# A change to a kernel

A Trainium2 kernel in raw Bass. Each change is traced through the code before it is run; then its result is given, and at the end why.

## The inputs

From the reference program:

~~~python
kernel_name = 'mk_vit_tower_postln_d1_tok_img1024_r4_6b3ebd'
~~~

The reference program's inputs, by name, type and shape:

~~~text
x: float32 [16, 3, 96, 96]
L0_tok_W_lin: float32 [256, 768]
L0_tok_b_lin: float32 [256]
L0_tok_class_token: float32 [1, 1, 256]
L0_tok_position_embeddings: float32 [1, 37, 256]
L0_attn_Wq: float32 [256, 1024]
L0_attn_Wk: float32 [256, 1024]
L0_attn_Wv: float32 [256, 512]
L0_attn_Wa: float32 [256, 8]
L0_attn_Wb: float32 [256, 8]
L0_attn_Wg: float32 [256, 512]
L0_attn_Wo: float32 [512, 256]
L0_attn_A_log: float32 [8]
L0_attn_dt_bias: float32 [8]
L0_attn_conv_q: float32 [1024, 4]
L0_attn_conv_k: float32 [1024, 4]
L0_attn_conv_v: float32 [512, 4]
L0_attn_o_norm_w: float32 [64]
L0_ffn_weight_q: int8 [256, 256]
L0_ffn_weight_scale: float32 [256]
L0_ffn_bias: float32 [256]
~~~

## The kernel

This version passes the check below. Parts that the changes do not touch are left out, as marked.

~~~python
from contextlib import ExitStack
import numpy as np
import concourse.bass as bass
from concourse import mybir
F32 = mybir.dt.float32
BF16 = mybir.dt.bfloat16
I8 = mybir.dt.int8
I32 = mybir.dt.int32
ALU = mybir.AluOpType
ACT = mybir.ActivationFunctionType
AX = mybir.AxisListType
P = 128
NSEQ, T, TP = 16, 37, 40
NT = NSEQ * TP
SPT = 3
TT = SPT * TP
NTILE = -(-NSEQ // SPT)
NTP = NTILE * TT
D = 256
DC = D // P
NF = 6
NPATCH = T - 1
H, KD, VD = 8, 128, 64
NPAIR = H // 2
KS = 4
BL = 10
NB = TP // BL
HSEQ = NSEQ // 2
HTOK = HSEQ * T
HALF = SPT * TT
EPS_NORM2 = 1e-12
EPS_RMS = 1e-5
EPS_LN = 1e-5
EPS_Q = 1e-6
MAGIC = 12582912.0
NR = (BL - 1) * (BL - 1)
TRI = 2 * BL
C_ID = 0
C_IDB = C_ID + P
C_ME = C_IDB + NT
C_MD = C_ME + NT
C_BO = C_MD + NT
C_LOC = C_BO + TT
C_TI = C_LOC + BL
C_END = C_TI + 2 * NTILE * BL
PART = 32
KPART = 2 * PART + H
def tiles_of(half):
    return [(n, min(TT, NT - n * TT), (n - half * SPT) * TT) for n in range(half * SPT, (half + 1) * SPT)]
ZEROED = 1 + 2 * 5 + 2 + 4 + 4
def first(pair):
    return isinstance(pair, int) and pair == 0
def rows_of(n):
    return min(TT, NT - n * TT)
def vit_layer(nc, xT, wlin, wq, wk, wv, wg, wab, wo, pos, vecs, taps, adt, onw, consts, sels, wffn, fvec, out):
    with ExitStack() as ctx:
        def sb(name, shape, dt=F32):
            return ctx.enter_context(nc.sbuf_tensor(name, shape, dt))
        def bank(name, dt=F32):
            return ctx.enter_context(nc.psum_tensor(name, [P, 2048 // mybir.dt.size(dt)], dt))
        def sem(name):
            return ctx.enter_context(nc.semaphore(name))
# ... lines 63 to 66 left out
        vec_sb = sb("vec_sb", [P, 2, DC])
        tap_sb = sb("tap_sb", [P, NPAIR * 5 * KS])
        wab_sb = sb("wab_sb", [P, DC, 2 * H])
        adt_sb = sb("adt_sb", [H, 2])
# ... lines 71 to 73 left out
        wv_sb = sb("wv_sb", [P, DC, 2 * VD])
        wg_sb = sb("wg_sb", [P, NPAIR * DC * 2 * VD])
        wo_sb = sb("wo_sb", [P, NPAIR, D])
        wf8 = sb("wf8", [P, DC * D // 4], I32)
        wf = sb("wf", [P, DC, D], BF16)
# ... lines 79 to 95 left out
        XPW = KS - 1 + NT
# ... lines 97 to 105 left out
        cs = sb("cs", [TT, 2 * NTILE])
        eq = sb("eq", [TT, NPAIR * 2 * NTILE])
        kn = sb("kn", [TT, 2 * NTILE])
        half_c = sb("half_c", [TT, 2 * NTILE])
# ... lines 110 to 114 left out
        EM = [EMs[:, h, :, :] for h in range(2)]
# ... lines 116 to 124 left out
        ZP = [ZPs[:, h, :, :, :] for h in range(2)]
        R = sb("R", [TT, NTILE, 2, VD])
# ... lines 127 to 133 left out
        OT = sb("OT", [P, NPAIR * NT])
# ... lines 135 to 137 left out
        def tiles_in(flat, j=0):
            return flat[0:TT, j * NTILE * D:(j + 1) * NTILE * D].rearrange("p (n d) -> p n d", d=D)
# ... lines 140 to 167 left out
        PA = [bank("PA0"), bank("PA1")]
        PS = [bank("PS0"), bank("PS1")]
        PR = ctx.enter_context(nc.psum_tensor("PR", [P, 2, 512], F32))
        PRF = PR[:, :, :].rearrange("p b n -> p (b n)")
        PQ = NTILE * NR
        PYV = ctx.enter_context(nc.psum_tensor("PYV", [P, 2, 512], F32))
        PY = [PYV[:, 0, :], PYV[:, 1, :]]
        PX = [PA[0], PA[1], PS[0], PS[1]]
        PSB = [PR[:, n, :].bitcast(BF16) for n in range(2)]
# ... lines 177 to 195 left out
        proj_done = sem("proj_done")
        xp_copied = sem("xp_copied")
        conv0_made = [sem(f"conv0_made{c}") for c in range(5)]
        conv_tap = [sem(f"conv_tap{c}") for c in range(5)]
        silu_done = [sem(f"silu_done{c}") for c in range(5)]
# ... lines 201 to 252 left out
        def _(sp):
# ... lines 254 to 257 left out
            sp.dma_start(wg_sb[:, :], wg).then_inc(wg_loaded, 16)
            with sp.Fori(1, NPAIR) as q:
                sp.wait_ge(proj_done, q * 10 - 10 + 4)
                sp.dma_start(wk_sb[:, :, :], wk[bass.ds(q, 1)].rearrange("a p c n -> (a p) c n")).then_inc(wk_loaded, 16)
# ... lines 262 to 271 left out
        def _(gp):
# ... lines 273 to 287 left out
            def off_diagonal(h, v):
                gp.wait_ge(scores_read, v * 8 + 2 * h + 2)
                gp.tensor_tensor(EM[h][:, 0, 0:NT], Xf[h][:, :], mask_e, ALU.mult).then_inc(et_made, 1)
            def k_norm(v):
                gp.wait_ge(blk_step, v * 6 + 3)
                gp.tensor_tensor(kn[:, :], n2[:, :], half_c[:, :], ALU.pow).then_inc(kn_made, 1)
            def o_scale(h, u):
                gp.wait_ge(o_step, u * 4 + 2 * h + 2)
                gp.tensor_tensor(onrm[h][:, :], omean[h][:, :], mhalf_c[:, 0:NTILE], ALU.pow).then_inc(onrm_made, 1)
                gp.wait_ge(onrm_made, u * 2 + h + 1)
                gp.wait_ge(og_made, u * 2 + h + 1)
                gp.tensor_tensor(ogn[:, :, h, :], og[h][:, :, :],
                                 onrm[h][:, :].unsqueeze(2).broadcast_to([TT, NTILE, VD]),
                                 ALU.mult).then_inc(ogn_made, 1)
            def body(u, v):
                if v is not None:
                    off_diagonal(0, v)
                    off_diagonal(1, v)
                    k_norm(v)
                if u is not None:
                    o_scale(0, u)
                    o_scale(1, u)
            body(None, 0)
            with gp.Fori(0, NPAIR - 1) as p:
                body(p, p + 1)
            body(NPAIR - 1, None)
            gp.wait_ge(tail_loaded, 16 * 4)
            for n in range(NTILE + 2):
# ... lines 316 to 330 left out
        def _(act):
# ... lines 332 to 343 left out
            act.dma_start(onw_sb[:, :], onw).then_inc(tail_loaded, 16)
            def copy_xp(c, half, w):
                act.wait_ge(proj_done, w * 10 + 2 * c + half + 1)
                if not first(w):
                    act.wait_ge(conv_tap[c], w * 3)
                dst = xp[c][:, KS - 1:XPW].rearrange("p (n t) -> p n t", t=TP)
                act.activation(dst[:, half * HSEQ:(half + 1) * HSEQ, 0:T],
                               PA[half][:, 0:HTOK].rearrange("p (n t) -> p n t", t=T),
                               ACT.Copy).then_inc(xp_copied, 1)
            def tap0(c, w):
                act.wait_ge(xp_copied, w * 10 + 2 * c + 2)
                if not first(w):
                    act.wait_ge(silu_done[c], w)
                act.activation(conv[c][:, 0:NT], xp[c][:, 0:NT], ACT.Copy,
                               scale=tap_sb[:, bass.ds(w * (5 * KS) + c * KS, 1)]).then_inc(conv0_made[c], 1)
            def silu(c, w):
                act.wait_ge(conv_tap[c], w * 3 + 3)
                if not first(w):
                    if c < 4:
                        act.wait_ge(scores_done, w * 8 - 2 + 2 * (c % 2))
                    else:
                        act.wait_ge(vtrans_done, w * 2)
                act.activation(kqv[c][:, 0:NT], conv[c][:, 0:NT], ACT.Silu).then_inc(silu_done[c], 1)
            def square_q(h, v):
                act.wait_ge(silu_done[2 + h], v + 1)
                if not first(v):
                    act.wait_ge(qnorm_done, v)
                act.activation(qsq[h][:, 0:NT], qT[h][:, 0:NT], ACT.Square).then_inc(sq_done, 1)
            def gate_half(half, u):
                act.wait_ge(gate_done, u * 2 + half + 1)
                act.activation(gate[:, half * SPT:(half + 1) * SPT, :],
                               PA[half][0:TT, 0:SPT * 2 * VD].rearrange("p (n v) -> p n v", v=2 * VD),
                               ACT.Silu).then_inc(gate_silu, 1)
            def copy_zp(h, j, u):
                act.wait_ge(zp_done, u * 6 + 3 * h + j + 1)
                act.activation(ZP[h][:, 2 * j:2 * j + 2, :, :].rearrange("p n m t -> p (n m t)"),
                               PS[(3 * h + j) % 2][0:TT, 0:4 * TT], ACT.Copy).then_inc(zp_copied, 1)
            def square_o(h, u):
                act.wait_ge(solve_done, u * 8 + 6 + h + 1)
                act.activation(osq[h][:, :, :].rearrange("p n v -> p (n v)"), PY[h][0:TT, 0:NTILE * VD],
                               ACT.Square).then_inc(osq_done, 1)
            def copy_ot(half, u):
                act.wait_ge(otrans_done, u * 2 + half + 1)
                n = HALF if half == 0 else NT - HALF
                act.activation(OT[:, bass.ds(u * NT + half * HALF, n)], PA[half][:, 0:n],
                               ACT.Copy).then_inc(ot_copied, 1)
            act.wait_ge(small_loaded, 16 * 5)
            act.activation(expA[:, :], adt_sb[:, 0:1], ACT.Exp).then_inc(alpha_act, 1)
            act.wait_ge(zeroed, ZEROED)
            copy_xp(0, 0, 0)
            copy_xp(0, 1, 0)
            tap0(0, 0)
            act.wait_ge(alphaz_done, 2)
            for j in range(2):
                act.activation(zabs[:, j * NT // 2:(j + 1) * NT // 2], PY[j][0:H, 0:NT // 2], ACT.Abs,
                               bias=adt_sb[:, 1:2]).then_inc(alpha_act, 1)
            act.wait_ge(beta_done, 1)
            act.activation(ebeta[:, :], PRF[0:TT, 0:NTILE * H], ACT.Exp, scale=-1.0).then_inc(beta_act, 1)
            act.wait_ge(alpha_act, 3)
            act.activation(zexp[:, :], zabs[:, :], ACT.Exp, scale=-1.0).then_inc(alpha_act, 1)
            act.wait_ge(alpha_act, 4)
            act.activation(zln[:, :], zexp[:, :], ACT.Ln, bias=1.0).then_inc(alpha_act, 1)
            copy_xp(1, 0, 0)
            copy_xp(1, 1, 0)
            tap0(1, 0)
            act.wait_ge(alpha_dve, 4)
            act.activation(alpha[:, :], zsp, ACT.Exp, scale=negA[:, 0:1]).then_inc(alpha_act, 1)
            copy_xp(2, 0, 0)
            copy_xp(2, 1, 0)
            tap0(2, 0)
            copy_xp(3, 0, 0)
            copy_xp(3, 1, 0)
            tap0(3, 0)
            copy_xp(4, 0, 0)
            copy_xp(4, 1, 0)
            tap0(4, 0)
            silu(0, 0)
            silu(1, 0)
            def body(u, v, w):
                U, V, W = u is not None, v is not None, w is not None
                if W: copy_xp(0, 0, w)
                if U: copy_zp(0, 0, u)
                if U: copy_zp(0, 1, u)
                if W: copy_xp(0, 1, w)
                if U: copy_zp(0, 2, u)
                if U: copy_zp(1, 0, u)
                if V: silu(2, v)
                if U: copy_zp(1, 1, u)
                if U: copy_zp(1, 2, u)
                if V: square_q(0, v)
                if W: tap0(0, w)
                if V: silu(3, v)
                if W: copy_xp(1, 0, w)
                if V: square_q(1, v)
                if W: copy_xp(1, 1, w)
                if V: silu(4, v)
                if W: tap0(1, w)
                if W: copy_xp(2, 0, w)
                if U: square_o(0, u)
                if W: copy_xp(2, 1, w)
                if W: tap0(2, w)
                if U: square_o(1, u)
                if U: gate_half(0, u)
                if U: gate_half(1, u)
                if W: silu(0, w)
                if W: copy_xp(3, 0, w)
                if W: copy_xp(3, 1, w)
                if W: tap0(3, w)
                if W: silu(1, w)
                if U: copy_ot(0, u)
                if U: copy_ot(1, u)
                if W: copy_xp(4, 0, w)
                if W: copy_xp(4, 1, w)
                if W: tap0(4, w)
            body(None, 0, 1)
            with act.Fori(0, NPAIR - 2) as p:
                body(p, p + 1, p + 2)
            body(NPAIR - 2, NPAIR - 1, None)
            body(NPAIR - 1, None, None)
            for n in range(NTILE + 3):
                if n < NTILE:
                    r = rows_of(n)
                    act.wait_ge(ln1_step, 3 * n + 3)
                    act.wait_ge(nm1_made, n + 1)
                    act.activation(h1[0:r, n, :], PX[n % 4][0:r, 0:D], ACT.Identity, bias=nm1[0:r, n:n + 1],
                                   scale=rs1[0:r, n:n + 1]).then_inc(h1_made, 1)
                if 1 <= n <= NTILE:
                    m = n - 1
                    r = rows_of(m)
                    act.wait_ge(q_step, 3 * m + 3)
                    act.activation(hr[0:r, m, :], h1[0:r, m, :], ACT.Copy, bias=MAGIC, scale=rqs[0:r, m:m + 1]).then_inc(hr_made, 1)
                    act.wait_ge(hr_made, m + 1)
                    act.activation(hq[0:r, m, :], hr[0:r, m, :], ACT.Copy, bias=-MAGIC).then_inc(hq_made, 1)
                if n >= 3:
                    m = n - 3
                    r = rows_of(m)
                    act.wait_ge(nmr_made, m + 1)
                    act.activation(res[0:r, m, :], x2[0:r, m, :], ACT.Identity, bias=nmr[0:r, m:m + 1],
                                   scale=rs2[0:r, m:m + 1]).then_inc(res_made, 1)
        @block.vector
        def _(dve):
            dve.wait_ge(small_loaded, 16 * 5)
            for m in range(DC):
                dve.tensor_scalar(posb[:, m, :], pos_sb[:, m, 1:T], vec_sb[:, 0, m:m + 1], None, ALU.add).then_inc(h_step, 1)
            dve.tensor_tensor(clsp[:, :], vec_sb[:, 1, :], pos_sb[:, :, 0], ALU.add).then_inc(h_step, 1)
            dve.wait_ge(zeroed, ZEROED)
            dve.wait_ge(h_step, 3)
            hv = hT[:, :, 0:NT].rearrange("p c (n t) -> p c n t", t=TP)
            for m in range(DC):
                dve.tensor_copy(hv[:, m, :, 0], clsp[:, m:m + 1].broadcast_to([P, NSEQ])).then_inc(h_step, 1)
            dve.wait_ge(sel_loaded, 16)
            dve.tensor_copy(sel[:, :], sel32[:, :]).then_inc(parts_step, 1)
            dve.wait_ge(patch_done, 1)
            for m in range(DC):
                for half in range(2):
                    src = (PA, PS)[m][half][:, 0:HSEQ * NPATCH].rearrange("p (n t) -> p n t", t=NPATCH)
                    dve.tensor_tensor(hv[:, m, half * HSEQ:(half + 1) * HSEQ, 1:T], src,
                                      posb[:, m:m + 1, :].broadcast_to([P, HSEQ, NPATCH]),
                                      ALU.add).then_inc(h_step, 1)
            def tap(c, j, w):
                if j == 1:
                    dve.wait_ge(conv0_made[c], w + 1)
                else:
                    dve.wait_ge(conv_tap[c], w * 3 + j - 1)
                dve.scalar_tensor_tensor(conv[c][:, 0:NT], xp[c][:, j:j + NT],
                                         tap_sb[:, bass.ds(w * (5 * KS) + c * KS + j, 1)],
                                         conv[c][:, 0:NT], ALU.mult, ALU.add).then_inc(conv_tap[c], 1)
            def taps(c, w):
                for j in range(1, KS):
                    tap(c, j, w)
            dve.wait_ge(alpha_act, 1)
            dve.tensor_scalar(negA[:, :], expA[:, :], -1.0, None, ALU.mult).then_inc(alpha_dve, 1)
            dve.wait_ge(alpha_act, 3)
            for j in range(2):
                dve.tensor_scalar(zpos[:, j * NT // 2:(j + 1) * NT // 2], PY[j][0:H, 0:NT // 2],
                                  adt_sb[:, 1:2], 0.0, ALU.add, ALU.max).then_inc(alpha_dve, 1)
            dve.wait_ge(beta_act, 1)
            dve.tensor_scalar(ebeta1[:, :], ebeta[:, :], 1.0, None, ALU.add).then_inc(beta_dve, 1)
            dve.wait_ge(beta_dve, 1)
            dve.reciprocal(rbeta[:, :], ebeta1[:, :]).then_inc(beta_dve, 1)
            dve.wait_ge(beta_dve, 2)
            dve.tensor_scalar(beta[:, :, :].rearrange("p n h -> p (n h)"), rbeta[:, :], 2.0, None, ALU.mult).then_inc(beta_dve, 1)
            taps(0, 0)
            dve.wait_ge(alpha_act, 5)
            dve.wait_ge(alpha_dve, 3)
            dve.tensor_tensor(zsp, zln, zpos, ALU.add).then_inc(alpha_dve, 1)
            taps(1, 0)
            dve.wait_ge(alpha_act, 6)
            dve.memset(alpha[:, :].rearrange("p (n t) -> p n t", t=TP)[:, :, 0], 0.0).then_inc(alpha_dve, 1)
            dve.wait_ge(alpha_dve, 5)
            dve.tensor_copy(parts[0:H, :], alpha[:, :]).then_inc(parts_step, 1)
            dve.wait_ge(parts_step, 2)
            dve.tensor_tensor(rest[0][:, :], alpha[:, :], parts[0:H, :], ALU.subtract).then_inc(parts_step, 1)
            dve.wait_ge(parts_step, 3)
            dve.tensor_copy(mid[:, :], rest[0][:, :]).then_inc(parts_step, 1)
# ... lines 539 to 544 left out
            def scan(h, v):
                dve.wait_ge(spread_a_done, v * 2 + h + 1)
                if not first(v):
                    dve.wait_ge(scores_read, v * 8)
                dve.tensor_tensor_scan(dec[h][:, :], PRF[0:TT, 0:NT], idb, 0.0,
                                       ALU.mult, ALU.add).then_inc(decay_scanned, 1)
            def a_half(h, half, v):
                n = HALF if half == 0 else NT - HALF
                k = 2 * h + half
                dve.wait_ge(decay_scanned, v * 2 + h + 1)
                dve.wait_ge(scores_done, v * 8 + k + 1)
                dve.tensor_tensor(Xf[h][:, half * HALF:half * HALF + n], PS[k % 2][0:TT, 0:n],
                                  dec[h][:, half * HALF:half * HALF + n], ALU.mult).then_inc(scores_read, 1)
            def own_block(h, v):
                dve.wait_ge(scores_read, v * 8 + 2 * h + 2)
                dve.tensor_tensor(Xd[h][:, 0:NT], Xf[h][:, :], mask_d, ALU.mult).then_inc(xd_made, 1)
            def gather(h, v):
                dve.wait_ge(xd_made, v * 2 + h + 1)
                dve.tensor_reduce(xg[:, h, :, :], Xd[h][:, :].rearrange("p (n b m) -> p n m b", b=SPT * NB, m=BL),
                                  AX.X, ALU.add).then_inc(xg_made, 1)
            def m_half(h, half, v):
                n = HALF if half == 0 else NT - HALF
                k = 4 + 2 * h + half
                dve.wait_ge(scores_done, v * 8 + k + 1)
                dve.tensor_tensor(EM[h][:, 1, half * HALF:half * HALF + n], PS[k % 2][0:TT, 0:n],
                                  dec[h][:, half * HALF:half * HALF + n], ALU.mult).then_inc(scores_read, 1)
            def block_scales(v):
# ... lines 572 to 585 left out
                dve.tensor_tensor(xgc[:, :, :, :].rearrange("p h n m -> p (h n) m"),
                                  xg[:, :, :, :].rearrange("p h n m -> p (h n) m"),
                                  cs[:, :].unsqueeze(2).broadcast_to([TT, 2 * NTILE, BL]), ALU.mult).then_inc(blk_step, 1)
            def q_norm(v):
                dve.wait_ge(qnorm_done, v + 1)
                dve.tensor_scalar(eq[:, bass.ds(v * (2 * NTILE), 2 * NTILE)], PR[0:TT, 1, PQ:PQ + 2 * NTILE],
                                  EPS_NORM2, EPS_RMS, ALU.max, ALU.mult).then_inc(eq_made, 1)
            def spread(h, v):
                dve.wait_ge(blk_step, v * 6 + 6)
                dve.tensor_tensor(spr[h][:, :].rearrange("p (n m u) -> p n m u", m=BL - 1, u=BL - 1),
                                  xgc[:, h, :, 1:BL].unsqueeze(3).broadcast_to([TT, NTILE, BL - 1, BL - 1]),
                                  place[:, 0:BL - 1].unsqueeze(1).unsqueeze(1).broadcast_to([TT, NTILE, BL - 1, BL - 1]),
                                  ALU.mult).then_inc(spread_made, 1)
            def sub_start(v):
                if not first(v):
                    dve.wait_ge(t0_made, v * 2)
                dve.tensor_copy(tri[:, :, :, :].rearrange("p h n u -> p (h n u)"), tri_init).then_inc(tri_step, 1)
            def sub_product(m, v):
                entries = PR[0:TT, :, 0:NTILE * NR].rearrange("p h (n m u) -> p h n m u", m=BL - 1, u=BL - 1)[:, :, :, m - 1, 0:m]
                dve.wait_ge(rep_done, v * 2 + 2)
                dve.wait_ge(tri_step, v * TRI + 2 * (BL - m) - 1)
                dve.tensor_tensor(tmp[:, :, :, 0:m], entries, tri[:, :, :, m:m + 1].broadcast_to([TT, 2, NTILE, m]),
                                  ALU.mult).then_inc(tri_step, 1)
            def sub_difference(m, v):
                dve.wait_ge(tri_step, v * TRI + 2 * (BL - m))
                dve.tensor_tensor(tri[:, :, :, 0:m], tri[:, :, :, 0:m], tmp[:, :, :, 0:m], ALU.subtract).then_inc(tri_step, 1)
            def sub_end(v):
                dve.wait_ge(tri_step, v * TRI + TRI - 1)
                dve.tensor_tensor(tric[:, :, :, :].rearrange("p h n u -> p (h n) u"),
                                  tri[:, :, :, :].rearrange("p h n u -> p (h n) u"),
                                  cs[:, :].unsqueeze(2).broadcast_to([TT, 2 * NTILE, BL]), ALU.mult).then_inc(tri_step, 1)
            def expand(h, v):
                if h == 0:
                    dve.wait_ge(tri_step, v * TRI + TRI)
                dve.tensor_tensor(T0[h][:, :].rearrange("p (n b u) -> p n b u", b=SPT * NB, u=BL),
                                  tric[:, h, :, :].unsqueeze(2).broadcast_to([TT, NTILE, SPT * NB, BL]),
                                  block_ones.rearrange("p (b u) -> p b u", u=BL).unsqueeze(1).broadcast_to(
                                      [TT, NTILE, SPT * NB, BL]), ALU.mult).then_inc(t0_made, 1)
            def rhs(half, v):
                if half == 0:
                    dve.wait_ge(kn_made, v + 1)
                    if not first(v):
                        dve.wait_ge(y_made, v * 6)
                dve.wait_ge(vtrans_done, v * 2 + half + 1)
                for h in range(2):
                    src = PA[half][0:TT, 0:SPT * 2 * VD].rearrange("p (n h v) -> p n h v", h=2, v=VD)[:, :, h, :]
                    dve.tensor_tensor(R[:, half * SPT:(half + 1) * SPT, h, :], src,
                                      kn[:, h * NTILE + half * SPT:h * NTILE + (half + 1) * SPT].unsqueeze(2)
                                      .broadcast_to([TT, SPT, VD]), ALU.mult).then_inc(r_made, 1)
            def y_round(h, j, u):
                dve.wait_ge(solve_done, u * 8 + 2 * j + h + 1)
                dve.tensor_tensor(y[h][:, :, :], R[:, :, h, :],
                                  PY[h][0:TT, 0:NTILE * VD].rearrange("p (n v) -> p n v", v=VD),
                                  ALU.subtract).then_inc(y_made, 1)
            def o_gate(h, u):
                dve.wait_ge(osq_done, u * 2 + h + 1)
                dve.wait_ge(gate_silu, u * 2 + 2)
                dve.tensor_tensor(og[h][:, :, :], PY[h][0:TT, 0:NTILE * VD].rearrange("p (n v) -> p n v", v=VD),
                                  gate[:, :, h * VD:(h + 1) * VD], ALU.mult).then_inc(og_made, 1)
            def o_norm(h, u):
                dve.wait_ge(osq_done, u * 2 + h + 1)
                dve.tensor_reduce(osum[h][:, :], osq[h][:, :, :], AX.X, ALU.add).then_inc(o_step, 1)
                dve.wait_ge(o_step, u * 4 + 2 * h + 1)
                dve.scalar_tensor_tensor(omean[h][:, :], osum[h][:, :], 1.0 / VD,
                                         eq[:, bass.ds(u * (2 * NTILE) + h * NTILE, NTILE)],
                                         ALU.mult, ALU.add).then_inc(o_step, 1)
            dve.wait_ge(cst_loaded, 16)
            def body(u, v, w):
                U, V, W = u is not None, v is not None, w is not None
                if V: scan(0, v)
                if V: tap(3, 1, v)
                if V: scan(1, v)
                if V: tap(4, 1, v)
                if V: tap(3, 2, v)
                if V: tap(4, 2, v)
                if V: tap(3, 3, v)
                if U: y_round(0, 0, u)
                if V: tap(4, 3, v)
                if V: a_half(0, 0, v)
                if V: a_half(0, 1, v)
                if U: y_round(1, 0, u)
                if V: own_block(0, v)
                if V: a_half(1, 0, v)
                if V: a_half(1, 1, v)
                if U: y_round(0, 1, u)
                if V: gather(0, v)
                if V: own_block(1, v)
                if U: y_round(1, 1, u)
                if V: m_half(0, 0, v)
                if V: m_half(0, 1, v)
                if V: gather(1, v)
                if U: y_round(0, 2, u)
                if V: block_scales(v)
                if U: y_round(1, 2, u)
                if V: m_half(1, 0, v)
                if V: spread(0, v)
                if V: m_half(1, 1, v)
                if V: spread(1, v)
                if V: q_norm(v)
                if V: sub_start(v)
                if W: taps(0, w)
                if V: rhs(0, v)
                if V: rhs(1, v)
                for m in range(BL - 1, 0, -1):
                    if V: sub_product(m, v)
                    if W and m % 3 == 0: tap(1, 4 - m // 3, w)
                    if V: sub_difference(m, v)
                    if U and m == 8: o_norm(0, u)
                    if U and m == 6: o_gate(0, u)
                    if U and m == 5: o_norm(1, u)
                    if U and m == 4: o_gate(1, u)
                if V: sub_end(v)
                if W: tap(2, 1, w)
                if V: expand(0, v)
                if W: tap(2, 2, w)
                if V: expand(1, v)
                if W: tap(2, 3, w)
            body(None, 0, 1)
            with dve.Fori(0, NPAIR - 2) as p:
                body(p, p + 1, p + 2)
            body(NPAIR - 2, NPAIR - 1, None)
            dve.wait_ge(tail_loaded, 16 * 4)
            dve.tensor_scalar(wo_sb[:, :, :], wo_sb[:, :, :], onw_sb[:, 0:1], None, ALU.mult).then_inc(wo_ready, 1)
            dve.tensor_copy(wf[:, :, :].rearrange("p c n -> p (c n)"), wf8[:, :].bitcast(I8)).then_inc(wo_ready, 1)
            dve.tensor_copy(idb16[:, :], ident).then_inc(wo_ready, 1)
            body(NPAIR - 1, None, None)
            def stats(n):
                r = rows_of(n)
                dve.wait_ge(x1_done, n + 1)
                dve.bn_stats(st1[0:r, n, :], PX[n % 4][0:r, 0:D]).then_inc(ln1_step, 1)
                dve.wait_ge(ln1_step, 3 * n + 1)
                dve.bn_aggr(mv1[0:r, n, :], st1[0:r, n, :]).then_inc(ln1_step, 1)
                dve.wait_ge(ln1_step, 3 * n + 2)
                dve.tensor_scalar(ve[0:r, 0, n:n + 1], mv1[0:r, n, 1:2], EPS_LN, None, ALU.add).then_inc(ln1_step, 1)
            def centre(n, mv, rs, nm, made, done):
                r = rows_of(n)
                dve.wait_ge(made, n + 1)
                dve.scalar_tensor_tensor(nm[0:r, n:n + 1], mv[0:r, n, 0:1], -1.0, rs[0:r, n:n + 1],
                                         ALU.mult, ALU.mult).then_inc(done, 1)
            def q_scale(n):
                r = rows_of(n)
                dve.wait_ge(h1_made, n + 1)
                dve.tensor_reduce(amax[0:r, n:n + 1], h1[0:r, n, :], AX.X, ALU.max, apply_absolute_value=True).then_inc(q_step, 1)
                dve.wait_ge(q_step, 3 * n + 1)
                dve.tensor_scalar(qs[0:r, n:n + 1], amax[0:r, n:n + 1], EPS_Q, 1.0 / 127.0, ALU.max, ALU.mult).then_inc(q_step, 1)
                dve.wait_ge(q_step, 3 * n + 2)
                dve.reciprocal(rqs[0:r, n:n + 1], qs[0:r, n:n + 1]).then_inc(q_step, 1)
            def clip(n):
                r = rows_of(n)
                dve.wait_ge(qT_done, n + 1)
                dve.tensor_scalar(hqT[:, n, :, 0:r], PSB[n % 2][:, 0:DC * TT].rearrange("p (c t) -> p c t", c=DC)[:, :, 0:r],
                                  -128.0, 127.0, ALU.max, ALU.min).then_inc(hqT_made, 1)
            def ln2(n):
                r = rows_of(n)
                dve.wait_ge(ffn_done, n + 1)
                dve.scalar_tensor_tensor(f2[0:r, n, :], PY[n % 2][0:r, 0:D], qs[0:r, n:n + 1], fv_sb[0:r, 0, :],
                                         ALU.mult, ALU.mult).then_inc(ffn_step, 1)
                dve.wait_ge(ffn_step, 2 * n + 1)
                dve.wait_ge(h1b_made, n + 1)
                dve.tensor_tensor(x2[0:r, n, :], f2[0:r, n, :], h1b[0:r, n, :], ALU.add).then_inc(ffn_step, 1)
                dve.wait_ge(ffn_step, 2 * n + 2)
                dve.bn_stats(st2[0:r, n, :], x2[0:r, n, :]).then_inc(ln2_step, 1)
                dve.wait_ge(ln2_step, 3 * n + 1)
                dve.bn_aggr(mv2[0:r, n, :], st2[0:r, n, :]).then_inc(ln2_step, 1)
                dve.wait_ge(ln2_step, 3 * n + 2)
                dve.tensor_scalar(ve[0:r, 1, n:n + 1], mv2[0:r, n, 1:2], EPS_LN, None, ALU.add).then_inc(ln2_step, 1)
            for n in range(NTILE + 4):
                if n < NTILE:
                    stats(n)
                if 1 <= n <= NTILE:
                    centre(n - 1, mv1, rs1, nm1, rs1_made, nm1_made)
                if 2 <= n <= NTILE + 1:
                    clip(n - 2)
                if 1 <= n <= NTILE:
                    q_scale(n - 1)
                if 2 <= n <= NTILE + 1:
                    ln2(n - 2)
                if 3 <= n <= NTILE + 2:
                    centre(n - 3, mv2, rs2, nmr, rs2_made, nmr_made)
        @block.tensor
        def _(pe):
            for j in range(NF):
                pe.wait_ge(patch_loaded[j], 32)
                for m in range(DC):
                    for half in range(2):
                        n = HSEQ * NPATCH
                        mm = pe.matmul((PA, PS)[m][half][:, 0:n], wlin_sb[:, j, m * P:(m + 1) * P],
                                       x_sb[:, j, half * n:(half + 1) * n], start=(j == 0), stop=(j == NF - 1))
            mm.then_inc(patch_done, 1)
            w_of = ((wk_sb, 0), (wk_sb, 1), (wq_sb, 0), (wq_sb, 1), (wv_sb, 0))
            landed = (wk_loaded, wk_loaded, wq_loaded, wq_loaded, wv_loaded)
            read = [None, None]
            def take(half, sem, value):
                if read[half] is not None:
                    pe.wait_ge(*read[half])
                read[half] = (sem, value)
            def project(c, half, w):
                if half == 0:
                    pe.wait_ge(landed[c], w * 16 + 16)
                wt, h = w_of[c]
                take(half, xp_copied, w * 10 + 2 * c + half + 1)
                for k in range(DC):
                    mm = pe.matmul(PA[half][:, 0:HTOK], wt[:, k, h * KD:(h + 1) * KD],
                                   hT[:, k, 0:NT].rearrange("p (n t) -> p n t", t=TP)[:, half * HSEQ:(half + 1) * HSEQ, 0:T],
                                   start=(k == 0), stop=(k == DC - 1))
                mm.then_inc(proj_done, 1)
            def gates(half, u):
                take(half, gate_silu, u * 2 + half + 1)
                for i, (n, _, _) in enumerate(tiles_of(half)):
                    for k in range(DC):
                        mm = pe.matmul(PA[half][0:TT, i * 2 * VD:(i + 1) * 2 * VD], hT[:, k, n * TT:(n + 1) * TT],
                                       wg_sb[:, bass.ds((u * DC + k) * (2 * VD), 2 * VD)], start=(k == 0), stop=(k == DC - 1))
                mm.then_inc(gate_done, 1)
            pe.wait_ge(small_loaded, 16 * 5)
            pe.wait_ge(h_step, 9)
            project(0, 0, 0)
            project(0, 1, 0)
            for j in range(2):
                for c in range(DC):
# ... lines 805 to 812 left out
            for c in range(1, 5):
                project(c, 0, 0)
                project(c, 1, 0)
            pe.wait_ge(cst_loaded, 16)
            pe.wait_ge(beta_act, 1)
            pe.wait_ge(wg_loaded, 16)
            pe.wait_ge(parts_step, 7)
            def spread_alpha(h, v):
                if h == 0:
                    if not first(v):
                        pe.wait_ge(tri_step, v * TRI)
                else:
                    pe.wait_ge(decay_scanned, v * 2 + 1)
                for a, b in ((0, 512), (512, NT)):
                    mm = pe.matmul(PRF[0:TT, a:b], sel[:, bass.ds((v * 2 + h) * TT, TT)], parts[:, a:b], start=True, stop=True)
                mm.then_inc(spread_a_done, 1)
            def q_norm(v):
                pe.wait_ge(sq_done, v * 2 + 2)
                pe.wait_ge(decay_scanned, v * 2 + 2)
                for h in range(2):
                    for n in range(NTILE):
                        k = PQ + h * NTILE + n
                        mm = pe.matmul(PR[0:TT, 1, k:k + 1], qsq[h][:, n * TT:(n + 1) * TT], ones[:, :], start=True, stop=True)
                mm.then_inc(qnorm_done, 1)
            def v_trans(half, v):
                pe.wait_ge(silu_done[4], v + 1)
                take(half, r_made, v * 4 + 2 * half + 2)
                for i, (n, _, _) in enumerate(tiles_of(half)):
                    mm = pe.transpose(PA[half][0:TT, i * P:(i + 1) * P], vT[:, n * TT:(n + 1) * TT], ident)
                mm.then_inc(vtrans_done, 1)
            def scores(k, v, u):
                q, h, half = k // 4, (k // 2) % 2, k % 2
                if k >= 2:
                    pe.wait_ge(scores_read, v * 8 + k - 1)
                elif u is not None:
                    pe.wait_ge(zp_copied, u * 6 + 5 + k)
                if half == 0:
                    pe.wait_ge(silu_done[2 * q + h], v + 1)
                    if q:
                        pe.wait_ge(silu_done[h], v + 1)
                for n, cols, off in tiles_of(half):
                    mm = pe.matmul(PS[k % 2][0:TT, off:off + cols], kT[h][:, n * TT:(n + 1) * TT],
                                   (kT, qT)[q][h][:, n * TT:n * TT + cols], start=True, stop=True)
                mm.then_inc(scores_done, 1)
            def replicate(h, v):
                pe.wait_ge(spread_made, v * 2 + h + 1)
                if h == 1:
                    pe.wait_ge(eq_made, v + 1)
                pe.matmul(PR[0:TT, h, 0:NTILE * NR], block_ones, spr[h][:, :], start=True, stop=True).then_inc(rep_done, 1)
            def zp(h, j, u):
                i = 3 * h + j
                if j == 0:
                    pe.wait_ge(t0_made, u * 2 + h + 1)
                    pe.wait_ge(et_made, u * 2 + h + 1)
                if i < 2:
                    pe.wait_ge(scores_read, u * 8 + 8)
                else:
                    pe.wait_ge(zp_copied, u * 6 + i - 1)
                for n in (2 * j, 2 * j + 1):
                    mm = pe.matmul(PS[i % 2][0:TT, (n % 2) * 2 * TT:(n % 2 + 1) * 2 * TT], T0[h][:, n * TT:(n + 1) * TT],
                                   EM[h][:, :, n * TT:(n + 1) * TT], start=True, stop=True)
                mm.then_inc(zp_done, 1)
            def solve(h, j, u):
                if j == 0:
                    pe.wait_ge(zp_copied, u * 6 + 3 * h + 3)
                    pe.wait_ge(r_made, u * 4 + 4)
                else:
                    pe.wait_ge(y_made, u * 6 + 2 * (j - 1) + h + 1)
                for n in range(NTILE):
                    mm = pe.matmul(PY[h][0:TT, n * VD:(n + 1) * VD], ZP[h][:, n, 1 if j == NB - 1 else 0, :],
                                   y[h][:, n, :] if j else R[:, n, h, :], start=True, stop=True)
                mm.then_inc(solve_done, 1)
            def o_trans(half, u):
                pe.wait_ge(ogn_made, u * 2 + 2)
                take(half, ot_copied, u * 2 + half + 1)
                for n, cols, off in tiles_of(half):
                    mm = pe.transpose(PA[half][:, off:off + cols],
                                      ogn[0:cols, n, :, :].rearrange("p h v -> p (h v)"), cst[0:cols, C_ID:C_ID + cols])
                mm.then_inc(otrans_done, 1)
            def body(u, v, w):
                U, V, W = u is not None, v is not None, w is not None
                if V: spread_alpha(0, v)
                if W: project(0, 0, w)
                if U: zp(0, 0, u)
                if V: spread_alpha(1, v)
                if U: zp(0, 1, u)
                if W: project(0, 1, w)
                if U: zp(0, 2, u)
                if U: zp(1, 0, u)
                if U: solve(0, 0, u)
                if U: zp(1, 1, u)
                if U: zp(1, 2, u)
                if W: project(1, 0, w)
                if V: scores(0, v, u)
                if V: scores(1, v, u)
                if U: solve(1, 0, u)
                if V: scores(2, v, u)
                if U: solve(0, 1, u)
                if V: scores(3, v, u)
                if W: project(1, 1, w)
                if U: solve(1, 1, u)
                if V: scores(4, v, u)
                if V: scores(5, v, u)
                if U: solve(0, 2, u)
                if W: project(2, 0, w)
                if V: scores(6, v, u)
                if U: solve(1, 2, u)
                if V: scores(7, v, u)
                if V: q_norm(v)
                if U: solve(0, 3, u)
                if W: project(2, 1, w)
                if U: solve(1, 3, u)
                if V: replicate(0, v)
                if V: replicate(1, v)
                if U: gates(0, u)
                if V: v_trans(0, v)
                if U: gates(1, u)
                if V: v_trans(1, v)
                if W: project(3, 0, w)
                if W: project(3, 1, w)
                if U: o_trans(0, u)
                if U: o_trans(1, u)
                if W: project(4, 0, w)
                if W: project(4, 1, w)
            body(None, 0, 1)
            with pe.Fori(0, NPAIR - 2) as p:
                read[:] = [(xp_copied, p * 10 + 19), (xp_copied, p * 10 + 20)]
                body(p, p + 1, p + 2)
            read[:] = [(xp_copied, NPAIR * 10 - 1), (xp_copied, NPAIR * 10)]
            body(NPAIR - 2, NPAIR - 1, None)
            body(NPAIR - 1, None, None)
            pe.wait_ge(wo_ready, 3)
            pe.wait_ge(ot_copied, 2 * NPAIR)
            def attn_out(n):
                r = rows_of(n)
                if n >= 4:
                    pe.wait_ge(h1_made, n - 3)
                for k in range(NPAIR):
                    pe.matmul(PX[n % 4][0:r, 0:D], OT[:, k * NT + n * TT:k * NT + n * TT + r], wo_sb[:, k, :],
                              start=(k == 0), stop=False)
                for c in range(DC):
                    mm = pe.matmul(PX[n % 4][0:r, c * P:(c + 1) * P], hT[:, c, n * TT:n * TT + r], ident,
                                   start=False, stop=(c == DC - 1))
                mm.then_inc(x1_done, 1)
            def q_trans(n):
                r = rows_of(n)
                pe.wait_ge(hq_made, n + 1)
                if n >= 2:
                    pe.wait_ge(hqT_made, n - 1)
                for c in range(DC):
                    mm = pe.transpose(PSB[n % 2][:, c * TT:c * TT + r], hq[0:r, n, c * P:(c + 1) * P], idb16[0:r, 0:r])
                mm.then_inc(qT_done, 1)
            def ffn(n):
                r = rows_of(n)
                pe.wait_ge(hqT_made, n + 1)
                if n >= 2:
                    pe.wait_ge(ffn_step, 2 * (n - 2) + 1)
                for c in range(DC):
                    mm = pe.matmul(PY[n % 2][0:r, 0:D], hqT[:, n, c, 0:r], wf[:, c, :], start=(c == 0), stop=(c == DC - 1))
                mm.then_inc(ffn_done, 1)
            for n in range(4):
                attn_out(n)
            for n in range(NTILE):
                q_trans(n)
                if n + 4 < NTILE:
                    attn_out(n + 4)
                ffn(n)
def constants():
    c = np.zeros((P, C_END), np.float32)
    r = np.arange(TT)
    blk, loc = r // BL, r % BL
    own = blk[:, None] == blk[None]
    c[:, C_ID:C_ID + P] = np.eye(P)
    c[0:TT, C_IDB:C_IDB + NT] = np.tile(np.eye(TT), (1, NTILE))[:, 0:NT]
    c[0:TT, C_ME:C_ME + NT] = np.tile(~own, (1, NTILE))[:, 0:NT]
    c[0:TT, C_MD:C_MD + NT] = np.tile(own, (1, NTILE))[:, 0:NT]
    c[0:TT, C_BO:C_BO + TT] = own
    c[0:TT, C_LOC:C_LOC + BL] = loc[:, None] == np.arange(BL)[None]
    c[0:TT, C_TI:C_TI + 2 * NTILE * BL] = np.tile(loc[:, None] == np.arange(BL)[None], (1, 2 * NTILE))
    return c
def selectors():
    c = np.zeros((KPART, H * TT), np.float32)
    for j in range(3):
        c[j * PART:j * PART + H] = np.repeat(np.eye(H), TT, axis=1)
    return c
def by_pair(w, width):
    return w.reshape(DC, P, NPAIR, width).transpose(2, 1, 0, 3)
def kernel(**inputs):
    import concourse.bacc as bacc
    from concourse.bass_utils import run_bass_kernel_spmd as run
    a = {k: np.asarray(v) for k, v in inputs.items()}
    g = lambda n: a["L0_" + n]
    x = a["x"].reshape(NSEQ, 3, 6, 16, 6, 16).transpose(1, 3, 5, 0, 2, 4).reshape(NF, P, NSEQ * NPATCH)
    wlin = g("tok_W_lin").T.reshape(NF, P, D)
    pos = g("tok_position_embeddings")[0].T.reshape(DC, P, T).transpose(1, 0, 2)
    vecs = np.stack([g("tok_b_lin").reshape(DC, P).T, g("tok_class_token").reshape(DC, P).T], 1)
    ck = g("attn_conv_k").reshape(NPAIR, 2, KD, KS)
    cq = g("attn_conv_q").reshape(NPAIR, 2, KD, KS)
    cv = g("attn_conv_v").reshape(NPAIR, 2 * VD, KS)
    taps = np.stack([ck[:, 0], ck[:, 1], cq[:, 0], cq[:, 1], cv], 1)
    wab = np.concatenate([g("attn_Wa"), g("attn_Wb")], 1).reshape(DC, P, 2 * H).transpose(1, 0, 2)
    arrays = {
        "xT": x, "wlin": wlin,
        "wq": by_pair(g("attn_Wq"), 2 * KD), "wk": by_pair(g("attn_Wk"), 2 * KD),
        "wv": by_pair(g("attn_Wv"), 2 * VD), "wg": by_pair(g("attn_Wg"), 2 * VD).transpose(1, 0, 2, 3).reshape(P, -1), "wab": wab,
        "wo": g("attn_Wo").reshape(NPAIR, P, D).transpose(1, 0, 2), "pos": pos, "vecs": vecs,
        "taps": taps.transpose(2, 0, 1, 3).reshape(P, -1),
        "adt": np.stack([g("attn_A_log"), g("attn_dt_bias")], 1),
        "onw": np.concatenate([g("attn_o_norm_w")] * 2).reshape(P, 1),
# ... lines 1022 to 1027 left out
    args = [nc.dram_tensor(k, v.shape, mybir.dt.from_np(v.dtype), kind="ExternalInput").ap() for k, v in arrays.items()]
    out = nc.dram_tensor("out_slots", (NT, D), F32, kind="ExternalOutput").ap()
# ... lines 1030 to 1033 left out
~~~

## The check

Each version is built for the chip and then run in the instruction-level simulator with its race detector on. The run must end, and the outputs must be finite and agree with the reference within bounds. A version can fail by a data race, a semaphore race, a deadlock, NaN or inf, wrong values, a read of memory that it has not written, or a refusal by the build. The simulator fills memory that was never written with NaN and refuses most reads of bytes that still belong to an earlier tile.

## Change 1, to the kernel above

~~~diff
--- before.py
+++ after.py
@@ -450,11 +450,11 @@
                 if W: copy_xp(3, 1, w)
                 if W: tap0(3, w)
                 if W: silu(1, w)
-                if U: copy_ot(0, u)
-                if U: copy_ot(1, u)
                 if W: copy_xp(4, 0, w)
                 if W: copy_xp(4, 1, w)
                 if W: tap0(4, w)
+                if U: copy_ot(0, u)
+                if U: copy_ot(1, u)
             body(None, 0, 1)
             with act.Fori(0, NPAIR - 2) as p:
                 body(p, p + 1, p + 2)
@@ -679,21 +679,21 @@
                 if U: y_round(1, 2, u)
                 if V: m_half(1, 0, v)
                 if V: spread(0, v)
+                if V: q_norm(v)
+                if V: spread(1, v)
                 if V: m_half(1, 1, v)
-                if V: spread(1, v)
-                if V: q_norm(v)
+                if V: rhs(0, v)
+                if V: rhs(1, v)
                 if V: sub_start(v)
                 if W: taps(0, w)
-                if V: rhs(0, v)
-                if V: rhs(1, v)
                 for m in range(BL - 1, 0, -1):
                     if V: sub_product(m, v)
                     if W and m % 3 == 0: tap(1, 4 - m // 3, w)
                     if V: sub_difference(m, v)
                     if U and m == 8: o_norm(0, u)
+                    if U and m == 7: o_norm(1, u)
                     if U and m == 6: o_gate(0, u)
-                    if U and m == 5: o_norm(1, u)
-                    if U and m == 4: o_gate(1, u)
+                    if U and m == 5: o_gate(1, u)
                 if V: sub_end(v)
                 if W: tap(2, 1, w)
                 if V: expand(0, v)
@@ -913,27 +913,27 @@
                 if U: solve(1, 1, u)
                 if V: scores(4, v, u)
                 if V: scores(5, v, u)
+                if W: project(2, 0, w)
                 if U: solve(0, 2, u)
-                if W: project(2, 0, w)
                 if V: scores(6, v, u)
+                if W: project(2, 1, w)
                 if U: solve(1, 2, u)
+                if V: q_norm(v)
                 if V: scores(7, v, u)
-                if V: q_norm(v)
+                if V: v_trans(0, v)
+                if V: v_trans(1, v)
                 if U: solve(0, 3, u)
-                if W: project(2, 1, w)
-                if U: solve(1, 3, u)
                 if V: replicate(0, v)
                 if V: replicate(1, v)
+                if U: solve(1, 3, u)
                 if U: gates(0, u)
-                if V: v_trans(0, v)
                 if U: gates(1, u)
-                if V: v_trans(1, v)
                 if W: project(3, 0, w)
                 if W: project(3, 1, w)
+                if W: project(4, 0, w)
+                if W: project(4, 1, w)
                 if U: o_trans(0, u)
                 if U: o_trans(1, u)
-                if W: project(4, 0, w)
-                if W: project(4, 1, w)
             body(None, 0, 1)
             with pe.Fori(0, NPAIR - 2) as p:
                 read[:] = [(xp_copied, p * 10 + 19), (xp_copied, p * 10 + 20)]
~~~

### Trace

1. The hunks in order:
 - ACT `body`: `copy_ot(0/1,u)` moves behind `copy_xp(4,*)` and `tap0(4,w)`. It touches PA0/PA1, OT, xp_copied and ot_copied.
 - DVE `body`: `q_norm` and `spread(1)` move ahead of `m_half(1,1)`, and both `rhs` ahead of `sub_start` and `taps(0,w)`. Touched: PR bank 1, PS1, PA, eq, R, kn. `o_norm(1)` goes from m==5 to m==7 and `o_gate(1)` from m==4 to m==5.
 - PE `body`: both halves of `project(2)` move earlier, `q_norm` goes ahead of `scores(7)`, and both `v_trans` go ahead of `solve(0,3)`. `replicate` goes ahead of `solve(1,3)`, and `project(4)` ahead of `o_trans`. Touched: PA, PS, PR, PY.

2. ACT/PE tail order. In a body with U and W, PE runs project(3), project(4), o_trans. ACT runs copy_xp(3), tap0(3), silu(1,w), copy_xp(4), tap0(4), copy_ot. The two orders agree on PA, and `take` in o_trans picks up copy_xp(4,half,w). Within one body this closes.

3. Does the value set at the loop head still name the last reader of PA? `read[:] = [(xp_copied, p * 10 + 19), (xp_copied, p * 10 + 20)]`. At p=0 the previous body is (None,0,1), whose last PA users are project(4,*,1). Its copies give 19 and 20, so this matches. At p=1 the previous body is (0,1,2), whose last PA users are now o_trans(*,0), read by copy_ot with ot_copied 1 and 2. project(0,0,3) waits only for xp_copied 29 and wk_loaded 64. ACT increments xp_copied to 29 before it issues copy_ot(0,0). The spread_alpha(0,2) wait, tri_step 40, is a DVE chain without copy_ot. So PE can write PA0 during ACT's read, which the Trainium skill's PSUM page calls a bank collision. This is a race candidate, reachable only at p=1.

4. DVE order in body(None,0,1). q_norm waits qnorm_done 1. PE q_norm needs sq_done 2 and decay_scanned 2, both supplied earlier by ACT and DVE. scores(6) needs scores_read 5, which is m_half(0,0). scores(7) needs 6, which is m_half(0,1). Both precede DVE q_norm. No circle forms.

5. PR bank 1. PE q_norm writes columns 486 to 497 after both scans. replicate(1) writes columns 0 to 485 and waits `eq_made, v + 1`. DVE's read at `PQ` is finished by then, so this closes.

6. v_trans in the prologue. v_trans(0,0) takes xp_copied 15 and v_trans(1,0) takes 16. ACT reaches both copies with no U work in between. project(3,0,1) then waits r_made 2, given by rhs(0,0), which needs kn_made 1 and vtrans_done 1. GpSimd's k_norm needs blk_step 3, and the lines of block_scales are partly left out. The call position of block_scales ahead of rhs is unchanged. taps(0,1) follows rhs, so silu(0,1) is fed. The prologue proceeds.

7. v_trans in the first loop trip, body(0,1,2). Does PE reach solve(0,3,0)? project(2,1,2) leaves read[1] = (xp_copied, 2*10+4+1+1 = 26). PE now meets `v_trans(1, v)`, whose `take` waits xp_copied >= 26, before `solve(0, 3, u)`. The 26th increment is copy_xp(2,1,2). ACT's unchanged lines read `copy_xp(2, 0, w)`, `square_o(0, u)`, `copy_xp(2, 1, w)`. square_o(0,0) waits `solve_done, u * 8 + 6 + h + 1` = 7.

8. The count of solve_done on PE before v_trans(1,1): solve(0,0), (1,0), (0,1), (1,1), (0,2), (1,2) give 6. The seventh is solve(0,3,0), placed behind v_trans(1,1). PE waits for ACT's copy_xp(2,1,2), ACT waits in square_o(0,0) for solve(0,3,0), and that instruction sits behind PE's wait. No other engine increments solve_done, and xp_copied comes only from copy_xp. Each engine takes its stream in order; the matmul queue's early weight load does not pass a semaphore wait that the sequencer holds. The circle is complete on every schedule.

9. v_trans(0,1) takes xp_copied 25. copy_xp(2,0,2) stands before square_o(0,0) on ACT, so half 0 passes and the stall is at half 1.

10. Remaining moves. o_norm(1) at m==7 and o_gate(0) at m==6 need osq_done 2 and gate_silu 2. PE's solve(1,3) and gates come after replicate, which needs only eq_made and spread_made, both issued earlier on DVE. These add no circle of their own.

11. Weighing: the circle of step 7 occurs at p=0 and is certain. The unordered PA access of step 3 needs p=1, which is never reached. The prologue shows no earlier fault. The forecast is a hang, with PE at v_trans(1,1) and ACT at square_o(0,0).

Verdict before the run: it deadlocks (chance of passing: 2 in 100).

### Result

The version deadlocked.

~~~text
DeadlockException: Deadlock detected!
simulate(): machine quiescent with 44 timeline(s) still parked — deadlock:
  core 0 I-1079: parked on SemWait { wait: SyncWait { sync_type: semaphore, id: 139, ant_name: Some("vtrans_done"), wait_mode: sem_ge_reg, wait_value: None, wait_reg: Some("DVE_tmp_910") }, receive_overhead_ns: 7 }
  core 0 I-165: parked on SemWait { wait: SyncWait { sync_type: semaphore, id: 160, ant_name: Some("o_step"), wait_mode: sem_ge_reg, wait_value: None, wait_reg: Some("Pool_tmp_162") }, receive_overhead_ns: 35 }
  core 0 I-2076: parked on SemWait { wait: SyncWait { sync_type: semaphore, id: 120, ant_name: Some("xp_copied"), wait_mode: sem_ge_reg, wait_value: None, wait_reg: Some("PE_tmp_2073") }, receive_overhead_ns: 29 }
[cut]
~~~

## Trying a fix

Steps 7 and 8 found this: I-2076, on `xp_copied` through `PE_tmp_2073`, fits `v_trans(1, v)`; I-1079 on `vtrans_done` fits `rhs(1, v)`, and I-165 on `o_step` fits `o_scale`. The list is cut. Step 3's PA gap, also after the loop, needs mending too.

~~~diff
--- before.py
+++ after.py
@@ -440,6 +440,6 @@
                 if W: tap0(1, w)
                 if W: copy_xp(2, 0, w)
+                if W: copy_xp(2, 1, w)
                 if U: square_o(0, u)
-                if W: copy_xp(2, 1, w)
                 if W: tap0(2, w)
                 if U: square_o(1, u)
@@ -936,8 +936,9 @@
                 if U: o_trans(1, u)
             body(None, 0, 1)
+            pe.wait_ge(xp_copied, 20)
             with pe.Fori(0, NPAIR - 2) as p:
-                read[:] = [(xp_copied, p * 10 + 19), (xp_copied, p * 10 + 20)]
+                read[:] = [(ot_copied, p * 2), (ot_copied, p * 2)]
                 body(p, p + 1, p + 2)
-            read[:] = [(xp_copied, NPAIR * 10 - 1), (xp_copied, NPAIR * 10)]
+            read[:] = [(ot_copied, 2 * NPAIR - 5), (ot_copied, 2 * NPAIR - 4)]
             body(NPAIR - 2, NPAIR - 1, None)
             body(NPAIR - 1, None, None)
~~~

`copy_xp(2, 1, w)` needs `project(2, 1, w)`, already ahead of `v_trans(1, v)`, so the circle opens. PA reuse then waits for `ot_copied` 0 and 2 in the loop, 3 and 4 behind it; the single wait for `xp_copied` 20 covers the prologue. Earlier `o_trans` takes cover later projections. No `copy_ot` depends on the next PE body. The remaining risks are the zero-valued register wait and left-out lines; a pass is likely. Chance of passing: 88 in 100.

The patched version passed the check.

The run confirms the two hunks together, neither alone; the patched version was not run on a chip. It cures the deadlock. Against "also after the loop": `v_trans(0, 3)` first waits for silu_done[4] of 4, behind both `copy_ot` of u=1 on ACT, so the new `read[:]` line after the loop is unneeded. `p * 2` orders half 0 behind both copies; at p=1 the value 1 would do for half 0. Swapping `v_trans(1, v)` and `solve(0, 3, u)` would also open the circle.

## Why change 1 failed

By the code's waits and in-order streams, a wait must not stand ahead of the instruction that its own increment needs. In the starting kernel both `v_trans` stood after `solve(1, 3, u)`, so solve_done 7 and 8 came without them.

For the second fault, PE may reuse a PA bank only after its last reader, now `copy_ot`; before the change that was `copy_xp(4, half, w)`, which the loop head named. A chip would hang too, since the waits are unsatisfiable there (not run).

The trace in hindsight. The forecast was right. Steps 7 and 8 decided it: 26 against solve_done 7 with six solves issued. Step 6 leaned on partly left-out block_scales, but the parked instructions fit a stall after the prologue. Step 3's second fault is real by the code but was not reached, so the first result does not show it. The patched version passed with both mended, so no run shows the second fault by itself.

To carry over. When an instruction with a wait is moved ahead of another producer on its engine, compute the wait's value and check whether the increment that meets it is queued behind an instruction waiting for that later producer. When the last reader in a loop body changes, recheck the wait set at the loop head.
